# A change to a kernel

A Trainium2 kernel in Tile for eight cores. Each change is traced through the code before it is run; then its result is given, and at the end why.

## The inputs

From the reference program:

~~~python
kernel_name = 'mk_xattn_ffn_d1_seqx_r2_380688'
~~~

The reference program's inputs, by name, type and shape, before any split over the cores:

~~~text
x: bfloat16 [8, 512, 1024]
ctx_512: bfloat16 [8, 512, 256]
L0_ffn_select_weight: bfloat16 [8, 1024, 8]
L0_ffn_select_mean_diff: bfloat16 [8, 1024]
L0_ffn_imp_center: bfloat16 [8]
L0_ffn_imp_slope: bfloat16 [8]
L0_ffn_lora_update: bfloat16 [8, 1024, 8]
L0_ffn_lora_degen: bfloat16 [8, 1024, 8]
L0_ffn_bias_w: bfloat16 [8, 1024]
L0_ffn_debias_w: bfloat16 [8, 1024]
~~~

## The kernel

This version passes the check below.

~~~python
from contextlib import ExitStack
import concourse.bass as bass
from concourse import mybir
from concourse.kernels.custom_comms.operand import get_peer_info
from concourse.libnrt import ArmIdentity
BF = mybir.dt.bfloat16
F32 = mybir.dt.float32
ALU = mybir.AluOpType
ACTF = mybir.ActivationFunctionType
AX = mybir.AxisListType
ET = mybir.EngineType
E = 1024
EPS = 1e-5
SCALE = 1.0 / (32.0 ** 0.5)
KMAX2 = (75.0 / (32.0 * SCALE)) ** 2
NCH = 4
def input_shard_spec():
    s = (("core_a", "core_b", "hbm"), None, None)
    return {"x": s, "ctx_512": s}
def chip(arm):
    base = int(arm) - int(arm) % 8
    by_rank = {a.logical % 8: a.pa for a in (ArmIdentity(base + j, n=512) for j in range(8))}
    return [by_rank[r] for r in range(8)]
def kernel(tc, ins, outs):
    nc = tc.nc
    x, ctx = ins["x"], ins["ctx_512"]
    out = outs[0]
    st = ExitStack()
    const = st.enter_context(tc.sbuf_pool(name="const", bufs=1))
    work = st.enter_context(tc.sbuf_pool(name="work", bufs=3))
    fx = st.enter_context(tc.sbuf_pool(name="fx", bufs=2))
    ptp = st.enter_context(tc.sbuf_pool(name="ptp", bufs=5))
    ps_s = st.enter_context(tc.psum_pool(name="ps_s", bufs=2))
    ps_o = st.enter_context(tc.psum_pool(name="ps_o", bufs=1))
    ps_m = st.enter_context(tc.psum_pool(name="ps_m", bufs=1))
    x_all = const.tile([128, 4, E], BF, name="x_all")
    x_sb = [x_all[:, i, :] for i in range(4)]
    c_sb = const.tile([128, 4, 256], BF, name="c_sb")
    nc.sync.dma_start(out=x_sb[0][:, 0:512], in_=x[0, 0:128, 0:512])
    nc.scalar.dma_start(out=c_sb[:], in_=ctx[0].rearrange("(p c) e -> p c e", p=128))
    nc.sync.dma_start(out=x_sb[0][:, 512:1024], in_=x[0, 0:128, 512:1024])
    for qc in range(1, 4):
        nc.sync.dma_start(out=x_sb[qc], in_=x[0, qc * 128:(qc + 1) * 128, :])
    w_raw = const.tile([128, 8, 4, 16], BF, name="w_raw")
    u_raw = const.tile([128, 8, 4, 16], BF, name="u_raw")
    g_raw = const.tile([128, 8, 4, 16], BF, name="g_raw")
    mdb = const.tile([24, E], BF, name="mdb")
    dgT = const.tile([73, E], BF, name="dgT")
    mdn = const.tile([24, E], BF, name="mdn")
    nc.sync.dma_start(out=mdn[0:8, :], in_=ins["L0_ffn_select_mean_diff"][:, :])
    nc.sync.dma_start(out=mdn[8:16, :], in_=ins["L0_ffn_debias_w"][:, :])
    nc.sync.dma_start(out=mdn[16:24, :], in_=ins["L0_ffn_bias_w"][:, :])
    for t_, nm in ((w_raw, "L0_ffn_select_weight"), (u_raw, "L0_ffn_lora_update"), (g_raw, "L0_ffn_lora_degen")):
        for v in range(4):
            for g in range(2):
                nc.sync.dma_start(
                    out=t_[32 * v:32 * v + 32].rearrange("p n (h g) r -> p (n h) g r", h=2)[:, :, g],
                    in_=ins[nm].ap().rearrange("n (h v g p b) s -> v g p (n h) (b s)", h=2, v=4, g=2, p=32, b=2)[v, g])
    cen_b = const.tile([128, 8], BF, name="cen_b")
    slp_b = const.tile([128, 8], BF, name="slp_b")
    nc.scalar.dma_start(out=cen_b[:], in_=ins["L0_ffn_imp_center"].ap().rearrange("(o n) -> o n", o=1).broadcast_to([128, 8]))
    nc.scalar.dma_start(out=slp_b[:], in_=ins["L0_ffn_imp_slope"].ap().rearrange("(o n) -> o n", o=1).broadcast_to([128, 8]))
    ident = const.tile([128, 128], BF, name="ident")
    nc.gpsimd.memset(ident[:], 1.0)
    nc.gpsimd.affine_select(out=ident[:], in_=ident[:], compare_op=ALU.is_equal, fill=0.0, base=0,
                            pattern=[[-1, 128]], channel_multiplier=1)
    zed = const.tile([128, 512], BF, name="zed")
    nc.vector.memset(zed[:], 0.0)
    kT = const.tile([128, 2, 4, 128], BF, name="kT")
    v_sb = const.tile([128, 4, 8, 33], BF, name="v_sb")
    nc.gpsimd.memset(v_sb[:], 1.0)
    qT = [const.tile([128, 8, 128], BF, name=f"qT{i}") for i in range(4)]
    mhalf = const.tile([128, 1], F32, name="mhalf")
    nc.gpsimd.memset(mhalf[:], -0.5)
    def rstd(ve):
        rs = work.tile([128, 1], F32, tag="rs", name="rs")
        nc.gpsimd.tensor_tensor(out=rs[:], in0=ve[:], in1=mhalf[:], op=ALU.pow)
        return rs
    def prep_q(c):
        stt = work.tile([128, 2, 6], F32, tag="bst", name="bst")
        for hf in range(2):
            nc.vector.bn_stats(out=stt[:, hf, :], in_=x_sb[c][:, hf * 512:(hf + 1) * 512])
            if c and not hf:
                yield
        mv = work.tile([128, 2], F32, tag="mv", name="mv")
        nc.vector.bn_aggr(out=mv[:], in_=stt[:])
        ve = work.tile([128, 1], F32, tag="ve", name="ve")
        nc.vector.tensor_scalar_add(ve[:], mv[:, 1:2], EPS)
        rs = rstd(ve)
        yield
        q = [None, None]
        def norm(half):
            q[half] = work.tile([128, 4, 4, 32], BF, tag=f"q{half}", name="q")
            nc.vector.tensor_scalar(
                out=q[half][:].rearrange("p g v d -> p v g d"),
                in0=x_sb[c][:, half * 512:(half + 1) * 512].rearrange("p (v g d) -> p v g d", v=4, g=4),
                scalar1=mv[:, 0:1], scalar2=rs[:, 0:1], op0=ALU.subtract, op1=ALU.mult)
        def trans(half):
            pq = ps_m.tile([128, 4, 128], BF, tag="m", name="pq")
            for g in range(4):
                nc.tensor.transpose(pq[:, g, :], q[half][:, g].rearrange("p v d -> p (v d)"), ident[:])
            nc.vector.tensor_copy(qT[c][:, half * 4:half * 4 + 4, :], pq[:])
        norm(0)
        if c == 0:
            yield
        norm(1)
        yield
        if c == 1:
            pq = ps_m.tile([128, 8, 128], BF, tag="m", name="pq")
            for g in range(8):
                nc.tensor.transpose(pq[:, g, :], q[g // 4][:, g % 4].rearrange("p v d -> p (v d)"), ident[:])
            nc.vector.tensor_copy(qT[c][:], pq[:])
            yield
            return
        trans(0)
        yield
        trans(1)
        yield
    pk = [ps_s.tile([128, 4, 128], BF, tag="s", name=f"pk{i}") for i in range(2)]
    spot = ps_o.tile([128, 512], F32, tag="o", name="spot")
    def warm(k):
        for _ in range(k):
            nc.tensor.matmul(spot[:, 0:256], lhsT=zed[:, 0:128], rhs=zed[:, 0:256], start=True, stop=True)
    def prep_k(half):
        for t in range(4):
            nc.tensor.transpose(pk[half][:, t, :], c_sb[:, t, half * 128:(half + 1) * 128], ident[:])
    def copy_k(half, copy):
        copy(kT[:, half], pk[half][:])
    blk4 = const.tile([128, 4], BF, name="blk4")
    ones1 = const.tile([128, 1], BF, name="ones1")
    nc.vector.memset(ones1[:], 1.0)
    ksq = [const.tile([128, 4, 128], BF, name=f"ksq{i}") for i in range(2)]
    unsafe = const.tile([1, 1], mybir.dt.int32, name="unsafe")
    def k_norms():
        nrm = ps_s.tile([128, 2, 4, 4], F32, tag="s", name="nrm")
        for half in range(2):
            for t in range(4):
                nc.tensor.matmul(nrm[:, half, t, :], lhsT=ksq[half][:, t, :], rhs=blk4[:], start=True, stop=True)
        big = work.tile([128, 32], BF, tag="big", name="big")
        nc.vector.tensor_scalar(out=big[:], in0=nrm[:].rearrange("p a b c -> p (a b c)"), scalar1=KMAX2, scalar2=None,
                                op0=ALU.is_gt)
        yield
        cnt = ps_s.tile([1, 32], F32, tag="s", name="cnt")
        nc.tensor.matmul(cnt[:], lhsT=ones1[:], rhs=big[:], start=True, stop=True)
        nc.vector.tensor_reduce(out=unsafe[:], in_=cnt[:], axis=AX.X, op=ALU.max)
        yield
    def exact_attention():
        with tc.For_i(0, 4) as c:
            def xs(c0, w):
                return x_all[:, bass.ds(c, 1), bass.ds(c0, w)].rearrange("p o f -> p (o f)")
            stt = fx.tile([128, 2, 6], F32, tag="bst", name="bst")
            for hf in range(2):
                nc.vector.bn_stats(out=stt[:, hf, :], in_=xs(hf * 512, 512))
            mv = fx.tile([128, 2], F32, tag="mv", name="mv")
            nc.vector.bn_aggr(out=mv[:], in_=stt[:])
            ve = fx.tile([128, 1], F32, tag="ve", name="ve")
            nc.vector.tensor_scalar_add(ve[:], mv[:, 1:2], EPS)
            rs = fx.tile([128, 1], F32, tag="rs", name="rs")
            nc.gpsimd.tensor_tensor(out=rs[:], in0=ve[:], in1=mhalf[:], op=ALU.pow)
            qx = fx.tile([128, 2, 4, 128], BF, tag="qx", name="qx")
            for half in range(2):
                q = fx.tile([128, 4, 4, 32], BF, tag="q", name="q")
                nc.vector.tensor_scalar(
                    out=q[:].rearrange("p g v d -> p v g d"),
                    in0=xs(half * 512, 512).rearrange("p (v g d) -> p v g d", v=4, g=4),
                    scalar1=mv[:, 0:1], scalar2=rs[:, 0:1], op0=ALU.subtract, op1=ALU.mult)
                pq = ps_m.tile([128, 4, 128], BF, tag="m", name="pq")
                for g in range(4):
                    nc.tensor.transpose(pq[:, g, :], q[:, g].rearrange("p v d -> p (v d)"), ident[:])
                nc.vector.tensor_copy(qx[:, half], pq[:])
            with tc.For_i(0, 2) as half:
                ks = fx.tile([128, 512], BF, tag="ks", name="ks")
                nc.vector.tensor_copy(ks[:], kT[:, bass.ds(half, 1)].rearrange("p o c k -> p (o c k)"))
                vs = fx.tile([128, 4, 4, 33], BF, tag="vs", name="vs")
                nc.vector.tensor_copy(vs[:], v_sb[:, :, bass.ds(half * 4, 4), :])
                with tc.For_i(0, 4) as g:
                    qs = fx.tile([128, 128], BF, tag="qs", name="qs")
                    nc.vector.tensor_copy(qs[:], qx[:, bass.ds(half, 1), bass.ds(g, 1)].rearrange("p a b k -> p (a b k)"))
                    for kvl in range(4):
                        b = kvl * 32
                        sx = ps_s.tile([128, 512], F32, tag="s", name="sx")
                        nc.tensor.matmul(sx[:], lhsT=qs[b:b + 32, :], rhs=ks[b:b + 32, :],
                                         start=True, stop=True, tile_position=(b, 0))
                        nm = fx.tile([128, 1], F32, tag="nm", name="nm")
                        nc.vector.tensor_reduce(out=nm[:], in_=sx[:], axis=AX.X, op=ALU.max)
                        nc.vector.tensor_scalar(out=nm[:], in0=nm[:], scalar1=-SCALE, scalar2=None, op0=ALU.mult)
                        px = fx.tile([128, 4, 128], BF, tag="px", name="px")
                        nc.scalar.activation(out=px[:].rearrange("p c k -> p (c k)"), in_=sx[:], func=ACTF.Exp,
                                             scale=SCALE, bias=nm[:, 0:1])
                        pp = ps_m.tile([128, 4, 128], BF, tag="m", name="pp")
                        for t in range(4):
                            nc.tensor.transpose(pp[:, t, :], px[:, t, :], ident[:])
                        pxT = fx.tile([128, 4, 128], BF, tag="pxT", name="pxT")
                        nc.vector.tensor_copy(pxT[:], pp[:])
                        ox = ps_o.tile([128, 33], F32, tag="o", name="ox")
                        for t in range(4):
                            nc.tensor.matmul(ox[:], lhsT=pxT[:, t, :],
                                             rhs=vs[:, t, kvl, :],
                                             start=(t == 0), stop=(t == 3))
                        rx = fx.tile([128, 1], F32, tag="rx", name="rx")
                        nc.vector.reciprocal(rx[:], ox[:, 32:33])
                        xc = xs(half * 512 + g * 32 + kvl * 128, 32)
                        nc.vector.scalar_tensor_tensor(out=xc, in0=ox[:, 0:32], scalar=rx[:, 0:1], in1=xc,
                                                       op0=ALU.mult, op1=ALU.add)
        nc.vector.memset(kT[:], 0.0)
        nc.vector.memset(v_sb[:, :, :, 0:32], 0.0)
    wall = const.tile([128, 8, 8, 17], BF, name="wall")
    cmb = const.tile([128, 8, 17], F32, name="cmb")
    mean1 = const.tile([128, 128], BF, name="mean1")
    nc.gpsimd.memset(mean1[:], 1.0 / E)
    cen_s = const.tile([128, 8], F32, name="cen_s")
    FEAT = dict(h=2, v=4, g=2, p=32, b=2)
    def prep_ffn():
        nc.gpsimd.memset(dgT[64:73, :], 1.0)
        nc.gpsimd.tensor_tensor(out=cen_s[:], in0=cen_b[:], in1=slp_b[:], op=ALU.mult)
        nc.gpsimd.tensor_copy(wall[:, :, :, 0:8].rearrange("p k n s -> p n k s"),
                              w_raw[:].rearrange("p n j (b s) -> p n (j b) s", b=2))
        for hf in range(2):
            nc.vector.tensor_copy(mdb[:, hf * 512:hf * 512 + 512].rearrange("n (g v e) -> n v g e", g=2, v=4),
                                  mdn[:, hf * 512:hf * 512 + 512].rearrange("n (v g e) -> n v g e", g=2, v=4))
        yield
        pm = ps_m.tile([128, 8, 24], BF, tag="m", name="pm")
        mv_ = mdb[:].rearrange("n (j p b) -> n j b p", j=4, b=2)
        for kb in range(8):
            nc.tensor.transpose(pm[:, kb, :], mv_[:, kb // 2, kb % 2], ident[0:24, 0:24])
        mdT = const.tile([128, 8, 24], BF, name="mdT")
        nc.vector.tensor_copy(mdT[:], pm[:])
        yield
        nc.gpsimd.tensor_scalar(out=wall[:, :, :, 8], in0=mdT[:, :, 0:8], scalar1=-2.0, scalar2=None, op0=ALU.mult)
        nc.gpsimd.tensor_copy(wall[:, :, :, 9:17].rearrange("p k n s -> p n k s"),
                              u_raw[:].rearrange("p n j (b s) -> p n (j b) s", b=2))
        msk = const.tile([16, 8, 17], F32, name="msk")
        nc.gpsimd.memset(msk[:], -1.0)
        nc.gpsimd.memset(msk[:, :, 8:9], -0.5)
        nc.gpsimd.affine_select(out=msk[:, :, 0:9], in_=msk[:, :, 0:9], compare_op=ALU.is_equal, fill=0.0, base=0,
                                pattern=[[-1, 8], [0, 9]], channel_multiplier=1)
        nc.gpsimd.affine_select(out=msk[:, :, 9:17], in_=msk[:, :, 9:17], compare_op=ALU.is_equal, fill=0.0, base=-8,
                                pattern=[[-1, 8], [0, 8]], channel_multiplier=1)
        ones16 = const.tile([16, 128], F32, name="ones16")
        nc.gpsimd.memset(ones16[:], 1.0)
        yield
        gal = const.tile([128, 8, 8, 9], BF, name="gal")
        nc.gpsimd.tensor_copy(gal[:, :, :, 0:8].rearrange("p k n h -> p n k h"),
                              g_raw[:].rearrange("p n j (b h) -> p n (j b) h", b=2))
        nc.gpsimd.tensor_copy(gal[:, :, :, 8], mdT[:, :, 16:24])
        yield
        wk = [const.tile([128, 4 >> i, 136], F32 if i < 2 else BF, name=f"wk{i}") for i in range(3)]
        wv8 = wall[:].rearrange("p k n s -> p k (n s)")
        for i in range(3):
            a, m = (wv8, 4) if i == 0 else (wk[i - 1], 4 >> i)
            nc.gpsimd.tensor_tensor(out=wk[i][:], in0=a[:, 0:m], in1=a[:, m:2 * m], op=ALU.add)
        pc = ps_m.tile([16, 8, 17], F32, tag="m", name="pc")
        for kb in range(8):
            nc.tensor.matmul(pc[:].rearrange("p n s -> p (n s)"), lhsT=mdT[:, kb, 0:16],
                             rhs=wall[:, kb].rearrange("p n s -> p (n s)"), start=(kb == 0), stop=(kb == 7))
            if kb == 3:
                yield
        cm = const.tile([16, 8, 17], F32, name="cm")
        nc.vector.tensor_tensor(out=cm[:], in0=pc[:], in1=msk[:], op=ALU.mult)
        yield
        dv_ = dgT[0:72, :].rearrange("r (h v g p b) -> r h g b v p", **FEAT)
        def degen(hf):
            pd = ps_m.tile([72, 4, 128], BF, tag="m", name="pd")
            for kk in range(4):
                nc.tensor.transpose(pd[:, kk, :], gal[:, hf * 4 + kk].rearrange("p n h -> p (n h)"), ident[:])
            for g in range(2):
                nc.vector.tensor_copy(dv_[:, hf, g], pd[:, g * 2:g * 2 + 2].rearrange("r b (v p) -> r b v p", v=4))
        degen(0)
        yield
        degen(1)
        yield
        pcs = ps_m.tile([128, 136], F32, tag="m", name="pcs")
        nc.tensor.matmul(pcs[:], lhsT=mean1[:], rhs=wk[2][:, 0], start=True, stop=True)
        wm = const.tile([128, 136], BF, name="wm")
        nc.vector.tensor_copy(wm[:], pcs[:])
        for hf in range(2):
            wv = wall[:, hf * 4:hf * 4 + 4].rearrange("p k n s -> p k (n s)")
            nc.gpsimd.tensor_tensor(out=wv, in0=wv, in1=wm[:].unsqueeze(1).broadcast_to([128, 4, 136]),
                                    op=ALU.subtract)
        yield
        pb = ps_m.tile([128, 136], F32, tag="m", name="pb")
        nc.tensor.matmul(pb[:], lhsT=ones16[:], rhs=cm[:].rearrange("p n s -> p (n s)"), start=True, stop=True)
        nc.vector.tensor_copy(cmb[:].rearrange("p n s -> p (n s)"), pb[:])
        yield
    prio = const.tile([128, 8], F32, name="prio")
    nc.gpsimd.iota(prio[:], pattern=[[-1, 8]], base=8, channel_multiplier=0, allow_small_or_imprecise_dtypes=True)
    prn = [const.tile([128, 8, 18], F32, name=f"prn{ci}") for ci in range(NCH)]
    for ci in range(NCH):
        nc.vector.memset(prn[ci][:, :, 17:18], 1.0)
    x2 = [const.tile([128, E], BF, name=f"x2_{ci}") for ci in range(NCH)]
    xT = [const.tile([128, 8, 128], BF, name=f"xT{ci}") for ci in range(NCH)]
    PIECES = [[(0, E)], [(0, E)], [(0, 512), (512, 512)], [(c0, 256) for c0 in range(0, E, 256)]]
    SEM0 = [0, 1, 2, 4]
    gat = [[const.tile([128, 8, w], BF, name=f"gat{ci}_{c0}") for c0, w in PIECES[ci]] for ci in range(NCH)]
    bst2 = [const.tile([128, 4, 6], F32, name=f"bst2_{ci}") for ci in range(NCH)]
    class Round:
        def __init__(self, ci, half, gp, left):
            self.ci, self.half, self.gp, self.left, self.po = ci, half, gp, left, None
            self.closing = half == 1 and gp == 1
    def heads():
        for ci in range(NCH):
            for half in range(2):
                for gp in range(2):
                    r = Round(ci, half, gp, 8)
                    for gi in range(2):
                        for kvl in range(4):
                            yield ci, r, half, gp * 2 + gi, kvl
    def qk_exp(hs):
        sc = ps_s.tile([128, 3, 4, 128], F32, tag="s", name="sc")
        nc.tensor.matmul(sc[:, 0].rearrange("p t k -> p (t k)"), lhsT=zed[:, 0:128], rhs=zed[:], start=True, stop=True)
        for t in range(4):
            for i, (ci, r, half, g, kvl) in enumerate(hs):
                b = kvl * 32
                nc.tensor.matmul(sc[:, i, t], lhsT=kT[b:b + 32, half, t, :],
                                 rhs=qT[ci][b:b + 32, half * 4 + g], start=True, stop=True, tile_position=(b, 0))
        pt = ptp.tile([128, 3, 4, 128], BF, tag="pt", name="pt")
        n = len(hs)
        nc.scalar.activation(out=pt[:, 0:n].rearrange("p a b c -> p (a b c)"),
                             in_=sc[:, 0:n].rearrange("p a b c -> p (a b c)"), func=ACTF.Exp, scale=SCALE)
        while pre:
            pre.pop(0)()
        return pt
    def fv(r):
        j = r.half * 2 + r.gp
        return x2[r.ci][:, j * 256:j * 256 + 256]
    def natural(ap, c0, w):
        v0, h0 = c0 % 512 // 128, c0 // 512
        return ap.rearrange("p (h g v e) -> p h v g e", h=2, g=2, v=4)[:, h0, v0:v0 + w // 128]
    def pv(hd, pt):
        ci, r, half, g, kvl = hd
        if r.po is None:
            r.po = ps_o.tile([128, 8, 33], F32, tag="o", name="po")
        for t in range(4):
            nc.tensor.matmul(r.po[:, kvl * 2 + g % 2, :], lhsT=pt[:, t, :],
                             rhs=v_sb[:, t, half * 4 + kvl, :], start=(t == 0), stop=(t == 3))
        r.left -= 1
        if r.left:
            return
        rc = work.tile([128, 8], F32, tag="rc", name="rc")
        nc.vector.reciprocal(rc[:], r.po[:, :, 32])
        on = work.tile([128, 8, 32], F32, tag="on", name="on")
        nc.vector.tensor_tensor(out=on[:], in0=r.po[:, :, 0:32],
                                in1=rc[:].unsqueeze(2).broadcast_to([128, 8, 32]), op=ALU.mult)
        eng = nc.vector if r.closing else nc.gpsimd
        eng.tensor_tensor(out=fv(r).rearrange("p (k e) -> p k e", k=4),
                          in0=x_sb[ci][:, half * 512:half * 512 + 512].rearrange("p (k g e) -> p k g e", k=4, g=2)[:, :, r.gp],
                          in1=on[:].rearrange("p (k g) d -> p k (g d)", g=2), op=ALU.add)
    def stats(r):
        nc.vector.bn_stats(out=bst2[r.ci][:, r.half * 2 + r.gp, :], in_=fv(r))
    def turn(*rr):
        n = 2 * len(rr)
        ptr = pst([128, n, 128], BF, "ptr")
        for i in range(n):
            xv = fv(rr[i // 2]).rearrange("t (p b) -> t b p", b=2)
            nc.tensor.transpose(ptr[:, i, :], xv[:, i % 2], ident[:])
        j = (rr[0].half * 2 + rr[0].gp) * 2
        if tail[0]:
            yield
        nc.vector.tensor_copy(xT[rr[0].ci][:, j:j + n], ptr[:])
        yield
    tail = [False]
    spare = [False]
    pre = []
    turns = [0]
    def pst(shape, dt, name):
        turns[0] += spare[0]
        if turns[0] % 3:
            return ps_s.tile(shape, dt, tag="s", name=name)
        return ps_m.tile(shape, dt, tag="m", name=name)
    def ffn(ci, cc):
        mv = work.tile([128, 2], F32, tag="mv2", name="mv2")
        nc.vector.bn_aggr(out=mv[:], in_=bst2[ci][:])
        ve = work.tile([128, 1], F32, tag="ve2", name="ve2")
        nc.vector.tensor_scalar_add(ve[:], mv[:, 1:2], EPS)
        rs = rstd(ve)
        if tail[0]:
            yield
        sm = work.tile([128, 3], F32, tag="sm", name="sm")
        nc.gpsimd.tensor_scalar(out=sm[:, 0:1], in0=rs[:], scalar1=-1.0, scalar2=None, op0=ALU.mult)
        nc.gpsimd.tensor_scalar(out=sm[:, 1:2], in0=rs[:], scalar1=1.0, scalar2=None, op0=ALU.add)
        nc.gpsimd.tensor_tensor(out=sm[:, 2:3], in0=rs[:], in1=mv[:, 0:1], op=ALU.mult)
        hh = work.tile([128, 1], F32, tag="hh", name="hh")
        nc.vector.reciprocal(hh[:], ve[:])
        nc.vector.tensor_scalar(out=hh[:], in0=hh[:], scalar1=-E * EPS, scalar2=float(E), op0=ALU.mult, op1=ALU.add)
        yield
        pr = pst([128, 8, 17], F32, "pr")
        for kb in range(8):
            nc.tensor.matmul(pr[:].rearrange("p n s -> p (n s)"), lhsT=xT[ci][:, kb],
                             rhs=wall[:, kb].rearrange("p n s -> p (n s)"), start=(kb == 0), stop=(kb == 7))
            if kb == 3 and not tail[0]:
                yield
        df = work.tile([128, 8, 8], F32, tag="df", name="df")
        den = work.tile([128, 8], F32, tag="den", name="den")
        num = work.tile([128, 8], F32, tag="num", name="num")
        nc.vector.scalar_tensor_tensor(out=prn[ci][:, :, 0:17], in0=pr[:], scalar=rs[:, 0:1], in1=cmb[:],
                                       op0=ALU.mult, op1=ALU.add)
        nc.vector.tensor_scalar_add(den[:], prn[ci][:, :, 8], hh[:, 0:1])
        nc.vector.tensor_tensor(out=df[:], in0=prn[ci][:, :, 0:8], in1=prn[ci][:, :, 0:8], op=ALU.mult)
        nc.vector.reciprocal(den[:], den[:])
        nc.vector.tensor_reduce(out=num[:], in_=df[:], axis=AX.X, op=ALU.add)
        nc.vector.tensor_tensor(out=den[:], in0=den[:], in1=slp_b[:], op=ALU.mult)
        nc.vector.tensor_tensor(out=num[:], in0=num[:], in1=den[:], op=ALU.mult)
        nc.vector.tensor_tensor(out=num[:], in0=num[:], in1=cen_s[:], op=ALU.subtract)
        ez = work.tile([128, 8], F32, tag="ez", name="ez")
        def expz():
            nc.scalar.activation(out=ez[:], in_=num[:], func=ACTF.Exp, scale=-1.0)
        if tail[0]:
            expz()
        else:
            pre.append(expz)
        yield
        dd = work.tile([128, 8], F32, tag="dd", name="dd")
        nc.vector.tensor_scalar_add(dd[:], ez[:], 1.0)
        dm = work.tile([128, 1], F32, tag="dm", name="dm")
        nc.vector.tensor_reduce(out=dm[:], in_=dd[:], axis=AX.X, op=ALU.min)
        oh = work.tile([128, 8], F32, tag="oh", name="oh")
        nc.vector.scalar_tensor_tensor(out=oh[:], in0=dd[:], scalar=dm[:, 0:1], in1=prio[:],
                                       op0=ALU.is_equal, op1=ALU.mult)
        gm = work.tile([128, 1], F32, tag="gm", name="gm")
        nc.vector.reciprocal(gm[:], dm[:])
        cm = work.tile([128, 1], F32, tag="cm", name="cm")
        nc.vector.tensor_reduce(out=cm[:], in_=oh[:], axis=AX.X, op=ALU.max)
        z = work.tile([128, 73], BF, tag="z", name="z")
        nc.vector.tensor_scalar(out=z[:, 72:73], in0=gm[:], scalar1=-1.0, scalar2=sm[:, 2:3], op0=ALU.add, op1=ALU.mult)
        nc.vector.tensor_scalar(out=oh[:], in0=oh[:], scalar1=cm[:, 0:1], scalar2=gm[:, 0:1],
                                op0=ALU.is_equal, op1=ALU.mult)
        nc.vector.tensor_tensor(out=z[:, 0:72].rearrange("p (n s) -> p n s", s=9), in0=prn[ci][:, :, 9:18],
                                in1=oh[:].unsqueeze(2).broadcast_to([128, 8, 9]), op=ALU.mult)
        x_scale = work.tile([128, 1], F32, tag="xsc", name="x_scale")
        nc.vector.tensor_scalar(out=x_scale[:], in0=gm[:], scalar1=sm[:, 0:1], scalar2=sm[:, 1:2], op0=ALU.mult, op1=ALU.add)
        if ci == NCH - 1:
            xs = work.tile([128, 256], F32, tag="xs", name="xs")
            nc.vector.tensor_scalar(out=xs[:].rearrange("p (v g e) -> p v g e", g=2, e=64), in0=natural(x2[ci][:], 0, 256),
                                    scalar1=x_scale[:, 0:1], scalar2=None, op0=ALU.mult)
        yield
        pz = pst([73, 128], BF, "pz")
        nc.tensor.transpose(pz[:], z[:], ident[:])
        zT = work.tile([73, 128], BF, tag="zT", name="zT")
        nc.vector.tensor_copy(zT[:], pz[:])
        yield
        for pi, (c0, w) in enumerate(PIECES[ci]):
            y = gat[ci][pi]
            for c1 in range(0, w, 512):
                w1 = min(w, 512)
                cs = c0 + c1
                pf = pst([128, w1], F32, "pf")
                nc.tensor.matmul(pf[:], lhsT=zT[:], rhs=dgT[:, cs:cs + w1], start=True, stop=True)
                if ci == NCH - 1 and pi == 0:
                    nc.vector.tensor_tensor(out=y[:, 0, :], in0=pf[:], in1=xs[:], op=ALU.add)
                    continue
                yv = y[:, 0, c1:c1 + w1].rearrange("p (v g e) -> p v g e", g=2, e=64)
                pv_ = pf[:].rearrange("p (v g e) -> p v g e", g=2, e=64)
                for g in range(2):
                    nc.vector.scalar_tensor_tensor(out=yv[:, :, g], in0=natural(x2[ci][:], cs, w1)[:, :, g],
                                                   scalar=x_scale[:, 0:1], in1=pv_[:, :, g], op0=ALU.mult, op1=ALU.add)
                if c1 + 512 < w:
                    yield
            sem = cc.sems[SEM0[ci] + pi]
            for arm in tc.SwitchCoreId([ET.Pool], n=256):
                rank = arm.logical % 8
                pas = chip(arm)
                if rank == 0:
                    cc.wait_entry_barrier(synchronizes=[y[:, 1:8, :]])
                    cc.wait_inc(sem, sum(get_peer_info(pas[r], pas[0]).peer_dma_mask.bit_count()
                                         for r in range(1, 8)), acquire=[y[:, 1:8, :]])
                else:
                    p = get_peer_info(arm.pa, pas[0])
                    cc.remote_dma(y[:, rank, :], y[:, 0, :], remote_sem=sem, pid=p.peer_pid,
                                  routing_id=p.peer_routing_id, dma_engine_mask=p.peer_dma_mask)
            if ci < NCH - 1:
                for arm in tc.SwitchCoreId([ET.SP], n=256):
                    if arm.logical % 8 == 0:
                        nc.sync.dma_start(out=out[:, ci * 128:ci * 128 + 128, c0:c0 + w].rearrange("r t f -> t r f"),
                                          in_=y[:])
            yield
        if ci == NCH - 1:
            for arm in tc.SwitchCoreId([ET.SP], n=256):
                if arm.logical % 8 == 0:
                    for pi, (c0, w) in enumerate(PIECES[ci]):
                        nc.sync.dma_start(out=out[0, ci * 128:ci * 128 + 128, c0:c0 + w], in_=gat[ci][pi][:, 0, :])
                    for pi, (c0, w) in enumerate(PIECES[ci]):
                        nc.sync.dma_start(
                            out=out[1:8, ci * 128:ci * 128 + 128, c0:c0 + w].rearrange("r t f -> t r f"),
                            in_=gat[ci][pi][:, 1:8, :])
    with tc.collective(replica_groups=[list(range(8))], shared_outs=[g[:, 1:8, :] for gs in gat for g in gs],
                       sems=8) as cc:
        A, B, C = 0, 1, 2
        sched = {}
        def plan(gen, k0, *when):
            for dk, slot in when:
                sched.setdefault((k0 + dk, slot), []).append(gen)
        def run(k, slot):
            for gen in sched.pop((k, slot), []):
                next(gen, None)
        man = tc.manual_schedule(engines={ET.PE, ET.Activation, ET.DVE, ET.Pool})
        man.__enter__()
        pq0 = prep_q(0)
        next(pq0)
        nc.vector.tensor_reduce(out=blk4[:], in_=ident[:].rearrange("p (k d) -> p k d", d=32), axis=AX.X, op=ALU.max)
        warm(13)
        prep_k(0)
        prep_k(1)
        warm(4)
        for hf in range(2):
            nc.scalar.activation(out=ksq[hf][:], in_=pk[hf][:], func=ACTF.Square)
        copy_k(1, nc.scalar.copy)
        copy_k(0, nc.vector.tensor_copy)
        nc.gpsimd.tensor_copy(v_sb[:, :, :, 0:32], c_sb[:].rearrange("p c (k d) -> p c k d", d=32))
        kn = k_norms()
        next(pq0)
        next(kn)
        warm(4)
        next(pq0)
        next(kn)
        next(pq0)
        warm(3)
        flag = nc.values_load(unsafe[0:1, 0:1], min_val=0, max_val=128)
        with tc.If(flag > 0, preferred_fallthrough_block=False):
            exact_attention()
        plan(pq0, 1, (0, C))
        plan(prep_q(1), 0, (1, B), (1, C), (2, C), (3, C))
        plan(prep_ffn(), 0, (1, B), (2, C), (3, B), (3, C), (4, B), (4, C), (5, C), (6, C), (7, B), (8, B))
        plan(prep_q(2), 8, (-4, C), (-3, B), (2, C), (4, B), (8, B))
        plan(prep_q(3), 16, (-1, B), (1, C), (2, C), (4, B), (8, B))
        hs = list(heads())
        todo = []
        pts = []
        def after(h):
            nonlocal first, last_turn
            k, slot = (h + 1) // 4 + 1 - (h % 4 == 3), B if h % 4 == 1 else C
            r = hs[h][1] if h >= 0 else None
            if slot == C:
                if r is not None and r.left == 0:
                    j = r.half * 2 + r.gp
                    if h == len(hs) - 1:
                        last_turn = turn(r)
                        next(last_turn)
                    elif j == 0:
                        first = r
                    elif j == 1:
                        plan(turn(first, r), k + 1, (2, C) if r.ci == 0 else (0, C))
                    elif j == 2:
                        first = r
                        if r.ci == NCH - 1:
                            plan(turn(r), k + 1, (0, C))
                    else:
                        plan(turn(first, r), k + 1, (0, B))
                    if r.closing:
                        stats(r)
                    else:
                        todo.append((k + 1, r))
                if k and k % 8 == 0 and k < 32:
                    plan(ffn(k // 8 - 1, cc), k, (1, B), (2, B), (3, B), (4, C), (6, B),
                         (6, C), (7, B) if k == 24 else (7, C), (8, C), (8, C))
            run(k, slot)
            if slot == C:
                while todo and todo[0][0] <= k:
                    stats(todo.pop(0)[1])
        first = last_turn = None
        done = 0
        tiles = [hs[i:i + 3] for i in range(0, len(hs), 3)]
        for i in range(len(tiles) + 1):
            if i < len(tiles):
                pts.append(qk_exp(tiles[i]))
                spare[0] = i == len(tiles) - 1
            if i == 0:
                run(0, B)
                run(0, C)
                continue
            n = 0
            while done < (3 * i - 3 if i < len(tiles) else len(hs)) and n < (4 if i < len(tiles) else 16):
                tail[0] = done >= len(hs) - 4
                pv(hs[done], pts[done // 3][:, done % 3])
                if done % 2:
                    after(done)
                done += 1
                n += 1
                if done % 8 == 0 and i < len(tiles):
                    break
        for key in sorted(sched):
            run(*key)
        end = ffn(NCH - 1, cc)
        next(end)
        next(last_turn)
        for _ in end:
            pass
        man.__exit__(None, None, None)
    st.close()
~~~

## The check

Each version is built for the chip and then run in the instruction-level simulator with its race detector on. The run must end, and the outputs must be finite and agree with the reference within bounds. A version can fail by a data race, a semaphore race, a deadlock, NaN or inf, wrong values, a read of memory that it has not written, or a refusal by the build. The simulator fills memory that was never written with NaN and refuses most reads of bytes that still belong to an earlier tile. Tile gives a tile its slot at its first write; tiles of one tag take their slots in the order in which the code first writes them, while other ready work may be reordered; a deadlock over slots is found when the kernel is built.

## Change 1, to the kernel above

~~~diff
--- before.py
+++ after.py
@@ -69,6 +69,14 @@
     kT = const.tile([128, 2, 4, 128], BF, name="kT")
     v_sb = const.tile([128, 4, 8, 33], BF, name="v_sb")
     nc.gpsimd.memset(v_sb[:], 1.0)
+    HEAT = 768
+    other = [0]
+    def transpose(out, in_):
+        other[0] += in_.shape[-1] if len(in_.shape) == 2 else 128
+        nc.tensor.transpose(out, in_, ident[0:in_.shape[0], 0:in_.shape[0]])
+    def matmul(out, n, **kw):
+        other[0] += n
+        nc.tensor.matmul(out, **kw)
     qT = [const.tile([128, 8, 128], BF, name=f"qT{i}") for i in range(4)]
     mhalf = const.tile([128, 1], F32, name="mhalf")
     nc.gpsimd.memset(mhalf[:], -0.5)
@@ -98,7 +106,7 @@
         def trans(half):
             pq = ps_m.tile([128, 4, 128], BF, tag="m", name="pq")
             for g in range(4):
-                nc.tensor.transpose(pq[:, g, :], q[half][:, g].rearrange("p v d -> p (v d)"), ident[:])
+                transpose(pq[:, g, :], q[half][:, g].rearrange("p v d -> p (v d)"))
             nc.vector.tensor_copy(qT[c][:, half * 4:half * 4 + 4, :], pq[:])
         norm(0)
         if c == 0:
@@ -108,7 +116,7 @@
         if c == 1:
             pq = ps_m.tile([128, 8, 128], BF, tag="m", name="pq")
             for g in range(8):
-                nc.tensor.transpose(pq[:, g, :], q[g // 4][:, g % 4].rearrange("p v d -> p (v d)"), ident[:])
+                transpose(pq[:, g, :], q[g // 4][:, g % 4].rearrange("p v d -> p (v d)"))
             nc.vector.tensor_copy(qT[c][:], pq[:])
             yield
             return
@@ -117,8 +125,8 @@
         trans(1)
         yield
     pk = [ps_s.tile([128, 4, 128], BF, tag="s", name=f"pk{i}") for i in range(2)]
-    spot = ps_o.tile([128, 512], F32, tag="o", name="spot")
     def warm(k):
+        spot = ps_o.tile([128, 512], F32, tag="o", name="spot")
         for _ in range(k):
             nc.tensor.matmul(spot[:, 0:256], lhsT=zed[:, 0:128], rhs=zed[:, 0:256], start=True, stop=True)
     def prep_k(half):
@@ -222,7 +230,7 @@
         pm = ps_m.tile([128, 8, 24], BF, tag="m", name="pm")
         mv_ = mdb[:].rearrange("n (j p b) -> n j b p", j=4, b=2)
         for kb in range(8):
-            nc.tensor.transpose(pm[:, kb, :], mv_[:, kb // 2, kb % 2], ident[0:24, 0:24])
+            transpose(pm[:, kb, :], mv_[:, kb // 2, kb % 2])
         mdT = const.tile([128, 8, 24], BF, name="mdT")
         nc.vector.tensor_copy(mdT[:], pm[:])
         yield
@@ -251,7 +259,7 @@
             nc.gpsimd.tensor_tensor(out=wk[i][:], in0=a[:, 0:m], in1=a[:, m:2 * m], op=ALU.add)
         pc = ps_m.tile([16, 8, 17], F32, tag="m", name="pc")
         for kb in range(8):
-            nc.tensor.matmul(pc[:].rearrange("p n s -> p (n s)"), lhsT=mdT[:, kb, 0:16],
+            matmul(pc[:].rearrange("p n s -> p (n s)"), 136, lhsT=mdT[:, kb, 0:16],
                              rhs=wall[:, kb].rearrange("p n s -> p (n s)"), start=(kb == 0), stop=(kb == 7))
             if kb == 3:
                 yield
@@ -262,7 +270,7 @@
         def degen(hf):
             pd = ps_m.tile([72, 4, 128], BF, tag="m", name="pd")
             for kk in range(4):
-                nc.tensor.transpose(pd[:, kk, :], gal[:, hf * 4 + kk].rearrange("p n h -> p (n h)"), ident[:])
+                transpose(pd[:, kk, :], gal[:, hf * 4 + kk].rearrange("p n h -> p (n h)"))
             for g in range(2):
                 nc.vector.tensor_copy(dv_[:, hf, g], pd[:, g * 2:g * 2 + 2].rearrange("r b (v p) -> r b v p", v=4))
         degen(0)
@@ -307,7 +315,13 @@
                             yield ci, r, half, gp * 2 + gi, kvl
     def qk_exp(hs):
         sc = ps_s.tile([128, 3, 4, 128], F32, tag="s", name="sc")
-        nc.tensor.matmul(sc[:, 0].rearrange("p t k -> p (t k)"), lhsT=zed[:, 0:128], rhs=zed[:], start=True, stop=True)
+        fill, other[0] = HEAT - other[0], 0
+        if fill < 128:
+            other[0] = min(-fill, 384)
+        for f0 in range(0, fill if fill >= 128 else 0, 512):
+            w = min(fill - f0, 512)
+            nc.tensor.matmul(sc[:, f0 // 512].rearrange("p t k -> p (t k)")[:, 0:w], lhsT=zed[:, 0:128],
+                             rhs=zed[:, 0:w], start=True, stop=True)
         for t in range(4):
             for i, (ci, r, half, g, kvl) in enumerate(hs):
                 b = kvl * 32
@@ -352,7 +366,7 @@
         ptr = pst([128, n, 128], BF, "ptr")
         for i in range(n):
             xv = fv(rr[i // 2]).rearrange("t (p b) -> t b p", b=2)
-            nc.tensor.transpose(ptr[:, i, :], xv[:, i % 2], ident[:])
+            transpose(ptr[:, i, :], xv[:, i % 2])
         j = (rr[0].half * 2 + rr[0].gp) * 2
         if tail[0]:
             yield
@@ -385,7 +399,7 @@
         yield
         pr = pst([128, 8, 17], F32, "pr")
         for kb in range(8):
-            nc.tensor.matmul(pr[:].rearrange("p n s -> p (n s)"), lhsT=xT[ci][:, kb],
+            matmul(pr[:].rearrange("p n s -> p (n s)"), 136, lhsT=xT[ci][:, kb],
                              rhs=wall[:, kb].rearrange("p n s -> p (n s)"), start=(kb == 0), stop=(kb == 7))
             if kb == 3 and not tail[0]:
                 yield
@@ -434,7 +448,7 @@
                                     scalar1=x_scale[:, 0:1], scalar2=None, op0=ALU.mult)
         yield
         pz = pst([73, 128], BF, "pz")
-        nc.tensor.transpose(pz[:], z[:], ident[:])
+        transpose(pz[:], z[:])
         zT = work.tile([73, 128], BF, tag="zT", name="zT")
         nc.vector.tensor_copy(zT[:], pz[:])
         yield
@@ -444,7 +458,7 @@
                 w1 = min(w, 512)
                 cs = c0 + c1
                 pf = pst([128, w1], F32, "pf")
-                nc.tensor.matmul(pf[:], lhsT=zT[:], rhs=dgT[:, cs:cs + w1], start=True, stop=True)
+                matmul(pf[:], w1 // 2, lhsT=zT[:], rhs=dgT[:, cs:cs + w1], start=True, stop=True)
                 if ci == NCH - 1 and pi == 0:
                     nc.vector.tensor_tensor(out=y[:, 0, :], in0=pf[:], in1=xs[:], op=ALU.add)
                     continue
@@ -566,7 +580,10 @@
             if i == 0:
                 run(0, B)
                 run(0, C)
+                warm(5)
                 continue
+            if i == 1:
+                warm(2)
             n = 0
             while done < (3 * i - 3 if i < len(tiles) else len(hs)) and n < (4 if i < len(tiles) else 16):
                 tail[0] = done >= len(hs) - 4
~~~

### Trace

1. The hunks, in order.
   - `HEAT = 768`, `other = [0]`, `transpose`, `matmul`: build-time counter plus wrappers over `nc.tensor.transpose` and `nc.tensor.matmul`.
   - `trans`, the `c == 1` branch, `pm`, `pd`, `ptr`, `pz`: transposes go through the wrapper, so the identity slice is derived from `in_`. Tags "m" and "s".
   - `pc`, `pr`, `pf`: matmuls go through the wrapper with a count.
   - `spot` moves into `warm`: one new tile of tag "o" (bufs=1) per call.
   - `qk_exp`: the fixed 512-column zero matmul becomes zero to two matmuls into `sc[:, 0]` and `sc[:, 1]`.
   - Main loop: `warm(5)` at i = 0 and `warm(2)` at i = 1.
   No semaphore line changes.

2. Identity shapes. The wrapper passes `ident[0:in_.shape[0], 0:in_.shape[0]]`.
   - `q[half][:, g].rearrange("p v d -> p (v d)")` is [128,128], so the identity is 128 by 128 as before.
   - `mv_[:, kb // 2, kb % 2]`: `mdb` is [24,1024] viewed as n, j=4, b=2, p=128, leaving [24,128]. The identity is `ident[0:24, 0:24]`, the old operand.
   - `gal[...]` is [128,72] into `pd[:, kk, :]`, [72,128]; `z` is [128,73] into `pz`, [73,128]; `xv[:, i % 2]` is [128,128]. All get the full identity.
   Every operand equals the one it replaces.

3. Wrapper arguments. `matmul(out, n, **kw)` receives `out` and `n` positionally, and `lhsT`, `rhs`, `start`, `stop` by keyword; `out` is forwarded first. The accumulation flags `start=(kb == 0)` and `stop=(kb == 7)` pass through. The helpers are defined ahead of the calls to all their users, and no later local rebinds `transpose`, `matmul` or `other`. `other[0]` is only mutated as a list element, so no `nonlocal` is needed.

4. Range of `fill`. Could `sc[:, f0 // 512]` leave its three banks, or could `w` exceed `zed`'s 512 columns? Before the first `qk_exp`, `pq0` has been advanced four times: rs, norm(0), norm(1), trans(0). The last adds 4 × 128 = 512. `prep_k` calls `nc.tensor` directly and adds nothing. So the first fill is 256: f0 = 0, w = 256.
   With nothing counted, fill = 768: f0 = 0 with w = 512, then f0 = 512 with w = 256, indices 0 and 1.
   After eight `c == 1` transposes and nothing else, other = 1024 and fill = -256. No fill is issued and the carry is min(256, 384) = 256; the next fill is 512 if nothing is added.

5. The odd case: fill in 1..127 sets `other[0] = min(-fill, 384)`, a negative number. For fill = 127 the carry is -127, and the next fill is at most 895: w = 512, then 383, index still 1. A fill of 895 is at least 128, so the counter returns to 0; a next fill below 128 sets the carry anew, to no less than -127, so the negative does not build up. Odd counts such as 4 × 72 = 288 give fill 480, a legal width. The largest index is 1 and the largest w is 512, one bank per matmul, so the bound holds.

6. Does anything depend on the zero matmul that can now be absent? The exponential reads `sc[:, 0:n]`. The loops write `sc[:, i, t]` for all four t and every i < n, each 128 columns, so every read column gets a real score.
   There are 128 heads: 42 tiles of three and one of two. In the last, n = 2, banks 0 and 1 are fully rewritten and bank 2 is not read. A fill into bank 1 is harmless because i = 1 exists even there.

7. Can zeros survive or be added to? Fill and score matmuls all have `start=True`. The Trainium skill's PSUM page says such a matmul clears the written bits of the bank and overwrites its output, while data elsewhere in the bank stays. Each 128-column score is one matmul, so clearing another score's bits loses nothing. Order is also needed: the TensorE page states that matmuls start and complete in program order. The values are unchanged.

8. Row-tile collisions. The PSUM page warns that two different row tiles may not write one bank at once. Within a tile, head i keeps one `b = kvl * 32` and one bank (4 × 128 × 4 = 2048 bytes), so each bank sees one row tile. A fill uses all 128 rows, overlapping every row tile, so it cannot run beside the following score as a disjoint tile. Where the fill is absent, the slot's earlier tile had to be read and released first: two `sc` tiles on one slot are separated by the Scalar engine's exponential. The missing fill held no protection.

9. First write and slot. Without a fill, the first write of `sc` is the t = 0, i = 0 score matmul, which then takes the slot and its wait. `pt` and `sc` keep their order on tag "s", so no new ring appears.

10. Tag "o" with one slot. Sequence: `warm(13)`, `warm(4)`, `warm(4)`, `warm(3)`, the `ox` tiles inside the If, `warm(5)`, `warm(2)`, then `po`. Each `spot` has only TensorE writers and its handle dies with the call, so it is released after its last matmul.
   Could `po` already be live at `warm(2)`? At i = 0 the loop continues before `pv`. At i = 1 the bound is `3 * i - 3` = 0 with `done` = 0, so no `pv` is issued. At i = 2 the bound is 3 and the first `pv` makes `po`. Both warm-ups precede it, so the slot is not requested while `po` is held.

11. Warm-up data. `zed` is memset whole before use; `spot` is never read, so no stale bytes reach a result. Each of `po`'s groups starts with `start=True` and rewrites its 33-column block before its read. PSUM space is unchanged: 2 × 3 banks for "s", one for "o", one for "m", eight in all.

12. Weighing. Schedule order, copies, semaphores and remote writes are untouched; the arithmetic receives identical operands. The riskiest new access is the fill into `sc[:, 1]`, closed by the overwriting `start=True` scores that cover that bank before the exponential. The single "o" slot is closed by the zero bound at i = 1. The forecast is a pass.

Verdict before the run: it passes the check (chance of passing: 93 in 100).

### Result

The version passed the check.

## Why change 1 passed

A near version deadlocked:

~~~text
concourse.bass_interp.DeadlockException: Deadlock detected!
Tile ox_391 (needed by I-308, BassTileConditionalBlock from kernel.py::532) is waiting for a slot of tag 'o' of pool 'ps_o' (bufs=1); all of that tag's slots are held by spot_176.
If the tiles on a line above must be live at the same time, raise bufs= for their tag or give some of them another tag.
Core 0, ins I-468, InstMatmult from kernel.py::323 deadlocked waiting for instruction I-308, BassTileConditionalBlock from kernel.py::532 to start in instruction I-468
Core 0, ins I-468, InstMatmult from kernel.py::323 deadlocked waiting for instruction I-444, InstMatmult from kernel.py::190 to start in instruction I-468
[cut]
~~~

From that version to this one:

~~~diff
--- before.py
+++ after.py
@@ -126,6 +126,6 @@
         yield
     pk = [ps_s.tile([128, 4, 128], BF, tag="s", name=f"pk{i}") for i in range(2)]
-    spot = ps_o.tile([128, 512], F32, tag="o", name="spot")
     def warm(k):
+        spot = ps_o.tile([128, 512], F32, tag="o", name="spot")
         for _ in range(k):
             nc.tensor.matmul(spot[:, 0:256], lhsT=zed[:, 0:128], rhs=zed[:, 0:256], start=True, stop=True)
~~~

The easiest place to break is tag "o" of `ps_o`, which has `bufs=1` and is shared by `spot`, `ox` and `po`. Change 1 adds `warm(5)` and `warm(2)` after `with tc.If(flag > 0, preferred_fallthrough_block=False)`, while `exact_attention()` inside that If asks for `ox` in the same slot.

The line that keeps it right is `spot = ps_o.tile([128, 512], F32, tag="o", name="spot")` inside `warm`. Each call has its own tile, whose last access is that call's last matmul. The spots of `warm(13)`, `warm(4)`, `warm(4)` and `warm(3)` are finished before the If, and the next is first written after it.

The near version keeps one `spot` outside `warm`. Its accesses then span the If, so it cannot be released before `warm(2)`. The message says so: `ox_391`, needed by conditional block I-308, waits for the slot held by `spot_176`, while matmult I-468 waits for I-308. Counted in the printed code, I-468 (line 323) is the fill matmul of `qk_exp`, which comes after the If, and I-444 (line 190) is the `sx` matmul inside `exact_attention()`; the rest of the message is cut.

The kernel before the change also had one outer `spot`, but its last use, `warm(3)`, came before the If.

The deciding rule, from the message and the code: a slot stays held until its tile's last access, and a one-slot tag cannot serve another tile in between. The near version yields no program for a chip.

The trace in hindsight. Step 10 decided it: it lists the `spot` tiles, then `ox`, then `warm(5)`, `warm(2)` and `po`, and gives each call its own tile released after its last matmul. It did not say that a single outer `spot` would block `ox`, and step 12 ranked the fill into `sc[:, 1]` as riskiest; the near run shows the "o" slot is the sharper place. Recounted: first fill 768 - 512 = 256, every fill at most 895 with index at most 1, 128 heads in 42 tiles of three and one of two, eight banks. Step 9 is false in one detail: `pt` is not on tag "s" but on tag "pt" of `ptp`, and only `sc` is on "s"; its conclusion does not depend on that. Step 10's release after the last matmul was an inference; the pass settles it. The chip-side collision reasoning of step 8 is not run.

To carry over. When new uses of a tile from a one-slot tag are added after a conditional block that itself needs that tag, check that the tile is made anew for each use, so that none stays live across the block.
